# A change to a kernel

A Trainium2 kernel in raw Bass. Each change is traced through the code before it is run; then its result is given, and at the end why.

## The inputs

From the reference program:

~~~python
kernel_name = 'mk_macaron_d1_jaxref_r8_e4ce5d'
~~~

The reference program's inputs, by name, type and shape:

~~~text
L0_attn_x: float32 [2, 512, 256]
L0_attn_ln1_g: float32 [256]
L0_attn_ln1_b: float32 [256]
L0_attn_ln2_g: float32 [256]
L0_attn_ln2_b: float32 [256]
L0_attn_tm_decay: float32 [256]
L0_attn_tm_first: float32 [256]
L0_attn_tm_mk: float32 [1, 1, 256]
L0_attn_tm_mv: float32 [1, 1, 256]
L0_attn_tm_mr: float32 [1, 1, 256]
L0_attn_Wk: float32 [256, 256]
L0_attn_Wv: float32 [256, 256]
L0_attn_Wr: float32 [256, 256]
L0_attn_Wo: float32 [256, 256]
L0_attn_cm_mk: float32 [1, 1, 256]
L0_attn_cm_mr: float32 [1, 1, 256]
L0_attn_Wkey: float32 [1024, 256]
L0_attn_Wval: float32 [256, 1024]
L0_attn_Wcr: float32 [256, 256]
L0_ffn_router_w: float32 [8, 256]
L0_ffn_shared_gate: float32 [176, 256]
L0_ffn_shared_up: float32 [176, 256]
L0_ffn_shared_down: float32 [256, 176]
L0_ffn_w_gate: float32 [8, 176, 256]
L0_ffn_w_up: float32 [8, 176, 256]
L0_ffn_w_down: float32 [8, 256, 176]
~~~

## The kernel

This version passes the check below. Parts that the changes do not touch are left out, as marked.

~~~python
from contextlib import ExitStack
import concourse.bass as bass
import numpy as np
from concourse import mybir
B, S, H = 2, 512, 256
E, I, TOPK = 8, 176, 2
FF = 4 * H
P = 128
T = S // P
KH = H // P
EC = E * I // P
SC = 2
SR = I // SC
CC = EC + SC
MC = FF // P
GW = 104
ROUTER_AT = 96
LN_OF_PASS = [0, 1, 6, 7]
LN_OF_MIX = [2, 4]
LN_OF_CHAN = [3, 5]
BLOCK_OF_LN = [0, 1, 0, 0, 1, 1, 0, 1]
EPS = 1e-5
# ... lines 23 to 30 left out
def ring_steps():
    def experts(j, lo, hi):
        return [("expert", j, c) for c in range(lo, hi)]
    def shared(j, s):
        return [("shared", j, s)]
    def mix(w, b):
        return [(w, b, 0)]
    def key(b, lo, hi):
# ... lines 39 to 46 stand in the diff
            + experts(3, 0, 6) + shared(3, 1) + experts(3, 6, EC))
RING = ring_steps()
STEP = {step: n for n, step in enumerate(RING)}
ACT_READS = {"shared": 1, "expert": 1, "r": 2, "k": 0, "v": 0, "key": 2}
DVE_READS = {"shared": 1, "expert": 1, "r": 0, "k": 2, "v": 2, "key": 2}
def act_reads(n):
    return sum(ACT_READS[kind] + (kind == "shared" and i == 0) for kind, _, i in RING[:n + 1])
def dve_reads(n):
    return sum(DVE_READS[kind] for kind, _, _ in RING[:n + 1])
def macaron_kernel(nc, x_d, expert_gu_d, expert_down_d, shared_gu_d, shared_down_d,
                   rkv_d, wo_d, cr_d, key_d, val_d, vec_d, ident_d, tie_d, out_d):
# ... lines 58 to 60 left out
    with ctx:
        def sb(name, shape, dt=f32):
            return ctx.enter_context(nc.sbuf_tensor(name, shape, dt))
        def sem(name):
            return ctx.enter_context(nc.semaphore(name))
        expert_gu = sb("expert_gu", [P, EC, 2, KH, P], bf16)
        expert_down = sb("expert_down", [P, EC, H], bf16)
# ... lines 68 to 76 left out
        vec = sb("vec", [P, NVEC, KH])
        first_rel = sb("first_rel", [P, KH])
# ... lines 79 to 85 stand in the diff
        normed = sb("normed", [P, B, T, H])
        stats = sb("stats", [P, 8, T, 6])
# ... lines 88 to 93 stand in the diff
        hT = sb("hT", [P, KH, S + 1])
        delta = sb("delta", [P, KH, S])
        mixed = sb("mixed", [P, 3, KH, S])
        key_in = sb("key_in", [P, KH, S])
        cr_in = sb("cr_in", [P, KH, S])
        logitsT = sb("logitsT", [P, S])
        row_max = sb("row_max", [P, B, T])
        shifted = sb("shifted", [P, B, T, E])
        sig_neg = sb("sig_neg", [P, B, T, E])
        weight = sb("weight", [P, B, T, E])
        row_sum = sb("row_sum", [P, B, T])
        row_inv = sb("row_inv", [P, B, T])
# ... lines 106 to 108 left out
        comb = sb("comb", [P, T, E, 32], bf16)
        combT = sb("combT", [P, 2, S], bf16)
        sig_bf = sb("sig_bf", [P, 2, S], bf16)
        inner = sb("inner", [P, EC, S], bf16)
        shared_inner = sb("shared_inner", [SR, B, SC, S])
        ww_rel = sb("ww_rel", [P, KH, S])
        e2 = sb("e2", [P, KH, S])
        e2_inv = sb("e2_inv", [P, KH, S])
        sig_r = sb("sig_r", [P, KH, S])
        sig_cr = sb("sig_cr", [P, T, H])
        silu = sb("silu", [P, MC, S])
        key_stage = mixed[:, 0:2, :, :].rearrange("p a k s -> p (a k s)")
        shared_gu = sig_r[:].rearrange("p k s -> p (k s)")[:, 0:SC * 2 * KH * GW]
        comb_all = silu[:].rearrange("p m s -> p (m s)").bitcast(bf16)[:, 0:EC * S].rearrange("p (c s) -> p c s", s=S)
        sig_f = cr_in[0:SR]
        sig_key = inner[:, EC - 4:EC, :].rearrange("p c s -> p (c s)").bitcast(f32).rearrange("p (n s) -> p n s", s=S)
        rwkv = ww_rel
        bank = [ctx.enter_context(nc.psum_tensor(f"bank{n}", [P, S], f32)) for n in range(8)]
        OUT, TR = 4, 6
        def ring_bank(n, side):
            return bank[2 * side + n % 2]
        def tok(n, t):
# ... lines 131 to 137 stand in the diff
        GROUPS = [(0, 2), (2, 5), (5, 8), (8, 11)]
        gu_loaded = [sem(f"gu_loaded{n}") for n in range(len(GROUPS))]
# ... lines 140 to 146 left out
        consts_ready = sem("consts_ready")
        shared_lo_ready = sem("shared_lo_ready")
        bn_done = sem("bn_done")
# ... lines 150 to 164 stand in the diff
        key_in_ready = sem("key_in_ready")
        cr_in_ready = sem("cr_in_ready")
        key_in_lo_ready = sem("key_in_lo_ready")
        rwkv_ready = sem("rwkv_ready")
# ... lines 169 to 174 stand in the diff
        hT_copied = sem("hT_copied")
        exp_ready = sem("exp_ready")
        combT_ready = sem("combT_ready")
        act_read_ring = sem("act_read_ring")
        e2_ready = sem("e2_ready")
        key_in_hi_ready = sem("key_in_hi_ready")
# ... lines 181 to 186 stand in the diff
        key_w_lo_ready = sem("key_w_lo_ready")
        gain_ready = sem("gain_ready")
# ... lines 189 to 194 left out
        wo_made = sem("wo_made")
        cr_made = sem("cr_made")
# ... lines 197 to 209 stand in the diff
            sp.dma_start(key_stage, key_d).then_inc(key_loaded, 16)
            sp.dma_start(rkv_w[:, :, :, :], rkv_d).then_inc(rkv_loaded, 16)
            sp.dma_start(wo_w[:, :, :], wo_d).then_inc(wo_loaded, 16)
            sp.dma_start(cr_w[:, :, :], cr_d).then_inc(cr_loaded, 16)
            sp.dma_start(val_w[:, :, :], val_d).then_inc(val_loaded, 16)
            for b in range(B):
                for q in range(2):
                    sp.wait_ge(ffn_done, 2 * (2 + b) + q + 1)
                    sp.dma_start(out_d[b].rearrange("(t p) h -> p t h", p=P)[:, 2 * q:2 * q + 2, :],
                                 X1[:, b, 2 * q:2 * q + 2, :]).then_inc(stored, 16)
            sp.wait_ge(stored, 16 * 2 * B)
        @block.gpsimd
# ... lines 222 to 235 stand in the diff
                    pool.wait_ge(x12_ready, B)
                for c in range(lo, hi):
                    if j > 0:
                        pool.wait_ge(inner_ready, (j - 1) * EC + c + 1)
                    low, rows, high = expert_rows(c)
                    def row(e):
                        return combT[32 * (e % 4):32 * (e % 4) + 1, e // 4, :]
                    if high is not None:
                        g.partition_broadcast(comb_all[:, c, :], row(high)).then_inc(bcast_first, 1)
                        firsts[0] += 1
                        pool.wait_ge(bcast_first, firsts[0])
                        g.partition_broadcast(comb_all[0:rows, c, :], row(low),
                                              channels=rows).then_inc(bcast_ready, 1)
                    else:
                        g.partition_broadcast(comb_all[:, c, :], row(low)).then_inc(bcast_ready, 1)
                    pool.wait_ge(bcast_ready, j * EC + c + 1)
            def split_key_weights():
                pool.wait_ge(key_loaded, 16)
                kh, kl = (w[:, :, :].rearrange("p k m -> p (k m)") for w in (key_hi, key_lo))
                for n in range(4):
                    cols = slice(n * S, (n + 1) * S)
                    g.tensor_scalar(kh[:, cols], key_stage[:, cols], 1.0, None, ALU.mult).then_inc(key_w_hi_ready, 1)
                for n in range(4):
                    cols = slice(n * S, (n + 1) * S)
                    pool.wait_ge(key_w_hi_ready, n + 1)
                    g.tensor_tensor(kl[:, cols], key_stage[:, cols], kh[:, cols].bitcast(f32),
                                    ALU.subtract).then_inc(key_w_lo_ready, 1)
            def r_over_b(b):
                for k in range(KH):
                    pool.wait_ge(e2_ready, 4 * b + 2 * k + 2)
                    g.tensor_tensor(e2_inv[:, k, :], e2_inv[:, k, :], sig_r[:, k, :], ALU.mult).then_inc(gain_ready, 1)
# ... lines 267 to 273 stand in the diff
                if n == 0:
                    pool.wait_ge(half_ready, 1)
# ... lines 276 to 286 stand in the diff
            add_x1(0)
            r_over_b(1)
            inv_std(5)
            inv_std(6)
            add_x1(1)
# ... lines 292 to 297 stand in the diff
            a = nc.scalar.activation
            def filled(n, side):
                act.wait_ge(ring_filled, 2 * n + side + 1)
            def copy_actT(j):
                for k in range(KH):
                    act.wait_ge(transposed, KH * LN_OF_PASS[j] + k + 1)
                    a(actT_bf[:, j % 2, k, :], bank[TR + k][:, :], ACT.Copy).then_inc(actT_bf_ready, 1)
                for k in range(KH):
                    a(actT_hi[:, j % 2, k, :], bank[TR + k][:, :], ACT.Copy).then_inc(actT_copied, 1)
            def copy_hT(i, gain, offset):
                for k in range(KH):
                    act.wait_ge(transposed, KH * (i + 2) + k + 1)
                    if i in (1, 3):
                        act.wait_ge(mixed_ready, 3 * (i + 1))
                    if i == 2:
# ... lines 313 to 318 stand in the diff
                a(weight[:, j % 2], shifted[:, j % 2], ACT.Sigmoid).then_inc(exp_ready, 1)
            def copy_combT(j):
                act.wait_ge(combT_made, j + 1)
                if j:
                    act.wait_ge(bcast_ready, j * EC)
                a(combT[:].rearrange("p h s -> p (h s)"), bank[TR + 1][:, :].bitcast(bf16),
                  ACT.Copy).then_inc(combT_ready, 1)
            def expert(j, c):
                n = STEP["expert", j, c]
                filled(n, 0)
                a(sig_bf[:, n % 2, :], ring_bank(n, 0)[:, :], ACT.Sigmoid).then_inc(act_read_ring, 1)
            def shared(j, s):
                n = STEP["shared", j, s]
                filled(n, 0)
                if s == 0:
                    a(logitsT[ROUTER_AT:ROUTER_AT + E, :], ring_bank(n, 0)[ROUTER_AT:ROUTER_AT + E, :],
                      ACT.Copy).then_inc(act_read_ring, 1)
                a(sig_f[:, n % 2, :], ring_bank(n, 0)[0:SR, :], ACT.Sigmoid).then_inc(act_read_ring, 1)
# ... lines 337 to 343 left out
            def k_exp(b):
                n = STEP["k", b, 0]
                for k in range(KH):
                    act.wait_ge(dve_read_ring, dve_reads(n) - KH + k + 1)
                    a(e2[:, k, :], ww_rel[:, k, :], ACT.Exp).then_inc(e2_ready, 1)
                    a(e2_inv[:, k, :], ww_rel[:, k, :], ACT.Exp, scale=-1.0).then_inc(e2_ready, 1)
            def cr_sigmoid(b):
                for q in range(2):
# ... lines 352 to 354 left out
                    a(pair_of(sig_cr, q), bank[TR + q][:, :], ACT.Sigmoid).then_inc(sig_cr_ready, 1)
# ... lines 356 to 359 left out
            def key(b, i):
                n = STEP["key", b, i]
                if (b, i) > (0, 0):
                    last = STEP[("key", b, i - 1) if i else ("key", b - 1, MC // 2 - 1)]
                    act.wait_ge(dve_read_ring, dve_reads(last))
# ... lines 365 to 370 left out
            def experts(j, lo, hi):
                for c in range(lo, hi):
                    expert(j, c)
# ... lines 374 to 403 stand in the diff
            key(0, 3)
# ... lines 405 to 415 left out
            experts(2, 0, 4)
            shared(2, 1)
            experts(2, 4, 7)
# ... lines 419 to 426 stand in the diff
            experts(3, 6, EC)
        @block.vector
        def _(dve):
# ... lines 430 to 433 left out
            def take_stats(q, src, tiles=range(T)):
                b = BLOCK_OF_LN[q]
                for t in tiles:
                    v.bn_stats(stats[:, q, t, :], src[:, b, t, :]).then_inc(bn_done, 1)
                for t in tiles:
# ... lines 439 to 462 stand in the diff
                    v.tensor_tensor(actT_lo[:, j % 2, k, :], bank[TR + k][:, :],
                                    actT_hi[:, j % 2, k, :].bitcast(f32), ALU.subtract).then_inc(actT_lo_ready, 1)
            def shift_logits(j):
                b = j % 2
                dve.wait_ge(logits_made, j + 1)
                logits = bank[TR][:, 0:T * E].rearrange("p (t e) -> p t e", e=E)
                v.tensor_reduce(row_max[:, b, :], logits, AX.X, ALU.max).then_inc(max_ready, 1)
                dve.wait_ge(max_ready, j + 1)
                v.tensor_tensor(shifted[:, b], logits, row_max[:, b, :].unsqueeze(2).broadcast_to([P, T, E]),
                                ALU.subtract).then_inc(shift_ready, 1)
            def combine_weights(j, lo, hi):
                b = j % 2
                w = weight[:, b]
                for part in range(lo, hi):
                    if part == 0:
                        dve.wait_ge(exp_ready, j + 1)
                        v.reciprocal(sig_neg[:, b], sig_neg[:, b]).then_inc(soft_step, 1)
                        continue
                    dve.wait_ge(soft_step, (PARTS - 1) * j + part)
                    if part == 1:
                        v.tensor_tensor(w, w, sig_neg[:, b], ALU.mult).then_inc(soft_step, 1)
                    if part == 2:
                        v.tensor_reduce(row_sum[:, b, :], w, AX.X, ALU.add).then_inc(soft_step, 1)
                    if part == 3:
                        v.reciprocal(row_inv[:, b, :], row_sum[:, b, :]).then_inc(soft_step, 1)
                    if part == 4:
                        v.tensor_tensor(w, w, row_inv[:, b, :].unsqueeze(2).broadcast_to([P, T, E]),
                                        ALU.mult).then_inc(soft_step, 1)
                    if part == 5:
                        v.tensor_tensor(pair[:, :, :, :], w.unsqueeze(2).broadcast_to([P, T, E, E]),
                                        w.unsqueeze(3).broadcast_to([P, T, E, E]), ALU.subtract).then_inc(soft_step, 1)
                    if part == 6:
                        v.tensor_tensor(beats[:, :, :, :], pair[:, :, :, :],
                                        tie[:, :, :].unsqueeze(1).broadcast_to([P, T, E, E]),
                                        ALU.is_ge).then_inc(soft_step, 1)
                    if part == 7:
                        v.tensor_reduce(rank[:, :, :], beats[:, :, :, :], AX.X, ALU.add).then_inc(soft_step, 1)
                    if part == 8:
                        if j:
                            dve.wait_ge(combT_made, j)
                        v.scalar_tensor_tensor(comb[:, :, :, 0], rank[:, :, :], float(TOPK), w,
                                               ALU.is_lt, ALU.mult).then_inc(comb_ready, 1)
            def expert(j, c):
                n = STEP["expert", j, c]
                dve.wait_ge(act_read_ring, act_reads(n))
                filled(n, 1)
                v.tensor_tensor(inner[:, c, :], sig_bf[:, n % 2, :], ring_bank(n, 1)[:, :],
                                ALU.mult).then_inc(dve_read_ring, 1)
            def shared(j, s):
                n = STEP["shared", j, s]
                dve.wait_ge(act_read_ring, act_reads(n))
                filled(n, 1)
                v.tensor_tensor(shared_inner[:, j % 2, s, :], sig_f[:, n % 2, :], ring_bank(n, 1)[0:SR, :],
                                ALU.mult).then_inc(dve_read_ring, 1)
            def times_comb(j, lo, hi=None):
                for c in range(lo, lo + 1 if hi is None else hi):
                    dve.wait_ge(bcast_ready, j * EC + c + 1)
                    dve.wait_ge(dve_read_ring, dve_reads(STEP["expert", j, c]))
                    v.tensor_tensor(inner[:, c, :], inner[:, c, :], comb_all[:, c, :], ALU.mult).then_inc(inner_ready, 1)
# ... lines 522 to 535 stand in the diff
                    deltas[0] += 1
                    dve.wait_ge(hT_copied, deltas[0])
                    v.tensor_tensor(delta[:, k, :], hT[:, k, 1:S + 1], hT[:, k, 0:S], ALU.subtract).then_inc(delta_ready, 1)
            def mix_into(dst, m, k):
                return v.scalar_tensor_tensor(dst, delta[:, k, :], vec[:, m, k:k + 1], hT[:, k, 0:S], ALU.mult, ALU.add)
            def mix(b, w):
                if b == 0 and w == 0:
                    dve.wait_ge(key_w_lo_ready, 4)
                if b:
                    dve.wait_ge(ring_filled, 2 * STEP["rkv"[w], b - 1, 0] + 2)
                for k in range(KH):
                    dve.wait_ge(delta_ready, KH * 2 * b + k + 1)
                    mix_into(mixed[:, w, k, :], (MIX_R, MIX_K, MIX_V)[w], k).then_inc(mixed_ready, 1)
            def key_part(b):
# ... lines 550 to 552 left out
                for k in range(KH):
                    filled(n, k)
                    v.tensor_scalar(ww_rel[:, k, :], ring_bank(n, k)[:, :], first_rel[:, k:k + 1], 0.0,
                                    ALU.add, ALU.min).then_inc(dve_read_ring, 1)
            def wkv_part(b):
                n = STEP["v", b, 0]
                for k in range(KH):
                    filled(n, k)
                    dve.wait_ge(e2_ready, 4 * b + 2 * k + 1)
                    v.tensor_tensor(e2[:, k, :], e2[:, k, :], ring_bank(n, k)[:, :], ALU.mult).then_inc(dve_read_ring, 1)
                for k in range(KH):
                    dve.wait_ge(dve_read_ring, dve_reads(n) - KH + k + 1)
                    dve.wait_ge(gain_ready, KH * b + k + 1)
                    v.tensor_tensor(rwkv[:, k, :], e2[:, k, :], e2_inv[:, k, :], ALU.mult).then_inc(rwkv_ready, 1)
            def add_time_mix(b):
                for q in range(2):
                    dve.wait_ge(wo_made, 2 * b + q + 1)
                    dve.wait_ge(n2_ready, T * (b + 1))
                    v.tensor_tensor(pair_of(X2[:, b], q), bank[TR + q][:, :], pair_of(X2[:, b], q),
# ... lines 572 to 577 stand in the diff
                    mix_into(key_in[:, k, :], CMIX_K, k).then_inc(key_in_ready, 1)
# ... lines 579 to 584 left out
            def split_key_in(b):
                for k in range(KH):
                    dve.wait_ge(key_in_hi_ready, KH * b + k + 1)
                    v.tensor_tensor(actT_lo[:, b, k, :], key_in[:, k, :], actT_hi[:, b, k, :].bitcast(f32),
                                    ALU.subtract).then_inc(key_in_lo_ready, 1)
            def key_silu(b, i):
                n = STEP["key", b, i]
                for side in range(2):
# ... lines 593 to 598 left out
                    v.tensor_tensor(silu[:, m, :], sig_key[:, side, :], ring_bank(n, side)[:, :],
                                    ALU.mult).then_inc(dve_read_ring, 1)
            def finish_chan(b, q):
                dve.wait_ge(val_made, 2 * b + q + 1)
                dve.wait_ge(sig_cr_ready, 2 * b + q + 1)
                s = pair_of(sig_cr, q)
                v.tensor_tensor(s, s, bank[OUT + q][:, :], ALU.mult).then_inc(y_ready, 1)
                dve.wait_ge(y_ready, 2 * b + q + 1)
                dve.wait_ge(x12_ready, b + 1)
# ... lines 608 to 627 stand in the diff
            v.tensor_tensor(shared_gu_lo[:].rearrange("p s g k m -> p (s g k m)"), shared_gu,
                            shared_gu_hi[:].rearrange("p s g k m -> p (s g k m)").bitcast(f32),
                            ALU.subtract).then_inc(shared_lo_ready, 1)
            dve.wait_ge(consts_ready, 5)
            norm(1, X)
# ... lines 633 to 642 stand in the diff
            shared(0, 1)
            combine_weights(0, 6, PARTS)
            experts(0, 5, 7)
# ... lines 646 to 693 stand in the diff
            mix(1, 1)
            mix(1, 2)
            key_part(1)
# ... lines 697 to 703 stand in the diff
            mix_cr(1)
            mix_key(1)
# ... lines 706 to 712 stand in the diff
            key_silu(1, 2)
# ... lines 714 to 717 left out
            combine_weights(2, 0, PARTS)
            finish_chan(1, 0)
# ... lines 720 to 726 stand in the diff
            experts(2, 4, 7)
            split_actT(3)
# ... lines 729 to 740 stand in the diff
            finish_ffn(2, 1)
            experts(3, 0, 6)
            shared(3, 1)
            times_comb(3, 0, 3)
            for c in range(6, EC):
                expert(3, c)
                times_comb(3, c - 3)
            times_comb(3, 8, EC)
            finish_ffn(3, 0)
            finish_ffn(3, 1)
        @block.tensor
        def _(pe):
            mm = nc.tensor.matmul
# ... lines 754 to 759 left out
            def transpose_ln(q):
                b = BLOCK_OF_LN[q]
# ... lines 762 to 768 left out
                for k in range(KH):
                    for t in range(T):
                        if k == 0:
                            pe.wait_ge(normed_ready, T * q + t + 1)
                        last = nc.tensor.transpose(bank[TR + k][:, t * P:(t + 1) * P],
                                                   normed[:, b, t, k * P:(k + 1) * P], ident[:, :])
                    last.then_inc(transposed, 1)
            def transpose_logits(j):
# ... lines 777 to 779 left out
                for t in range(T):
                    last = nc.tensor.transpose(bank[TR][:, t * E:(t + 1) * E], logitsT[rows, t * P:(t + 1) * P],
                                               ident[rows, rows])
                last.then_inc(logits_made, 1)
            def transpose_comb(j):
                pe.wait_ge(comb_ready, j + 1)
                out = bank[TR + 1][:, :].bitcast(bf16)
                for h in range(2):
                    for t in range(T):
                        src = comb[:, t, 4 * h:4 * h + 4, :].rearrange("p e c -> p (e c)")
                        last = nc.tensor.transpose(out[:, h * S + t * P:h * S + (t + 1) * P], src, ident_bf[:, :])
                last.then_inc(combT_made, 1)
            def split_product(out, w_hi, w_lo, x_hi, x_lo):
                for k in range(KH):
                    for i, (w, x) in enumerate(((w_hi, x_hi), (w_hi, x_lo), (w_lo, x_hi))):
                        last = mm(out, w(k), x(k), start=(k == 0 and i == 0), stop=(k == KH - 1 and i == 2))
                return last
            def expert(j, c):
                n = STEP["expert", j, c]
                ring_free(n)
                if j == 0 and c in [lo for lo, _ in GROUPS]:
                    pe.wait_ge(gu_loaded[[lo for lo, _ in GROUPS].index(c)], 16)
                pe.wait_ge(actT_bf_ready, KH * (j + 1))
                for side in range(2):
                    for k in range(KH):
                        last = mm(ring_bank(n, side)[:, :], expert_gu[:, c, side, k, :], actT_bf[:, j % 2, k, :],
                                  start=(k == 0), stop=(k == KH - 1))
                    last.then_inc(ring_filled, 1)
            def shared(j, s):
                n = STEP["shared", j, s]
                ring_free(n)
                pe.wait_ge(actT_lo_ready, KH * (j + 1))
                for side in range(2):
                    rows = GW if (s, side) == (0, 0) else SR
                    split_product(ring_bank(n, side)[0:rows, :],
                                  lambda k: shared_gu_hi[:, s, side, k, 0:rows], lambda k: shared_gu_lo[:, s, side, k, 0:rows],
                                  lambda k: actT_hi[:, j % 2, k, :], lambda k: actT_lo[:, j % 2, k, :],
                                  ).then_inc(ring_filled, 1)
# ... lines 818 to 824 stand in the diff
                        pe.wait_ge(down_loaded, 16)
                        pe.wait_ge(shared_down_loaded, 16)
                    pe.wait_ge(dve_read_ring, dve_reads(STEP["shared", j, 1]))
                for t in (2 * q, 2 * q + 1):
                    cols = slice(t * P, (t + 1) * P)
                    for s in range(SC):
                        mm(tok(OUT, t), shared_inner[:, j % 2, s, cols], shared_down[:, s, :], start=(s == 0), stop=False)
                    for c in range(EC):
                        if t == 0:
                            pe.wait_ge(inner_ready, j * EC + c + 1)
                        last = mm(tok(OUT, t), inner[:, c, cols], expert_down[:, c, :], start=False, stop=(c == EC - 1))
                last.then_inc(down_made, 1)
            def rkv(w, b):
# ... lines 838 to 842 left out
                for m in range(KH):
                    for k in range(KH):
                        last = mm(ring_bank(n, m)[:, :], rkv_w[:, w, k, m * P:(m + 1) * P], mixed[:, w, k, :],
                                  start=(k == 0), stop=(k == KH - 1))
                    last.then_inc(ring_filled, 1)
            def project_out(b):
# ... lines 849 to 852 left out
                for t in range(T):
                    for k in range(KH):
                        last = mm(tok(TR, t), rwkv[:, k, t * P:(t + 1) * P], wo_w[:, k, :],
                                  start=(k == 0), stop=(k == KH - 1))
                    if t % 2:
                        last.then_inc(wo_made, 1)
            def chan_r(b):
# ... lines 860 to 863 left out
                for t in range(T):
                    for k in range(KH):
                        last = mm(tok(TR, t), cr_in[:, k, t * P:(t + 1) * P], cr_w[:, k, :],
                                  start=(k == 0), stop=(k == KH - 1))
                    if t % 2:
                        last.then_inc(cr_made, 1)
            def key(b, i):
# ... lines 871 to 875 left out
                for side in range(2):
                    ms = slice((2 * i + side) * P, (2 * i + side + 1) * P)
                    split_product(ring_bank(n, side)[:, :], lambda k: key_hi[:, k, ms], lambda k: key_lo[:, k, ms],
                                  lambda k: actT_hi[:, b, k, :], lambda k: actT_lo[:, b, k, :]).then_inc(ring_filled, 1)
            def value(b, i):
                for m in (2 * i, 2 * i + 1):
                    pe.wait_ge(dve_read_ring, dve_reads(STEP["key", b, i]) - 1 + m % 2)
# ... lines 883 to 889 stand in the diff
                        last = mm(tok(OUT, t), silu[:, m, t * P:(t + 1) * P], val_w[:, m, :],
                                  start=(m == 0 and t % 2 == 0), stop=(m == MC - 1), skip_group_check=True)
                        if m == MC - 1 and t == 1:
                            last.then_inc(val_made, 1)
                    last.then_inc(val_made if m == MC - 1 else val_step, 1)
# ... lines 895 to 901 stand in the diff
            shared(0, 0)
            expert(0, 2)
# ... lines 904 to 913 stand in the diff
            expert(0, 8)
            transpose_logits(1)
            experts(0, 9, EC)
# ... lines 917 to 935 stand in the diff
            value(0, 0)
# ... lines 937 to 979 left out
def kernel(**inputs):
# ... lines 981 to 985 left out
    down = a["ffn_w_down"].transpose(0, 2, 1).reshape(EC, P, H).transpose(1, 0, 2)
# ... lines 987 to 1016 left out
~~~

## The check

Each version is built for the chip and then run in the instruction-level simulator with its race detector on. The run must end, and the outputs must be finite and agree with the reference within bounds. A version can fail by a data race, a semaphore race, a deadlock, NaN or inf, wrong values, a read of memory that it has not written, or a refusal by the build. The simulator fills memory that was never written with NaN and refuses most reads of bytes that still belong to an earlier tile.

## Change 1, to the kernel above

~~~diff
--- before.py
+++ after.py
@@ -39,8 +39,7 @@
         return [("key", b, i) for i in range(lo, hi)]
     return (experts(0, 0, 2) + shared(0, 0) + experts(0, 2, 5) + shared(0, 1) + experts(0, 5, 8) + shared(1, 0)
             + experts(0, 8, EC)
-            + experts(1, 0, 9) + mix("r", 0) + experts(1, 9, 10) + mix("k", 0) + experts(1, 10, EC) + mix("v", 0)
-            + shared(1, 1)
+            + experts(1, 0, 9) + shared(1, 1) + mix("r", 0) + experts(1, 9, 10) + mix("k", 0) + experts(1, 10, EC) + mix("v", 0)
             + key(0, 0, 2) + mix("r", 1) + mix("k", 1) + mix("v", 1) + key(0, 2, 4)
             + key(1, 0, 4) + shared(2, 0)
             + experts(2, 0, 4) + shared(2, 1) + experts(2, 4, 8) + shared(3, 0) + experts(2, 8, EC)
@@ -79,7 +78,7 @@
         ident = sb("ident", [P, P])
         ident_bf = sb("ident_bf", [P, P], bf16)
         tie = sb("tie", [P, E, E])
-        minus_half = sb("minus_half", [P, 2, T])
+        minus_half = sb("minus_half", [P, T])
         X = sb("X", [P, B, T, H])
         X1 = sb("X1", [P, B, T, H])
         X2 = sb("X2", [P, B, T, H])
@@ -88,6 +87,7 @@
         mv = sb("mv", [P, 8, T, 2])
         var_eps = sb("var_eps", [P, 8, 2, T])
         rstd = sb("rstd", [P, 8, 2, T])
+        offset = sb("offset", [P, B, T])
         actT_hi = sb("actT_hi", [P, B, KH, S], f32r)
         actT_lo = sb("actT_lo", [P, B, KH, S], f32r)
         actT_bf = sb("actT_bf", [P, B, KH, S], bf16)
@@ -131,7 +131,9 @@
             return bank[n + t // 2][:, (t % 2) * H:(t % 2 + 1) * H]
         def pair_of(buf, q):
             return buf[:, 2 * q:2 * q + 2, :].rearrange("p t h -> p (t h)")
-        x_loaded = [sem(f"x_loaded{b}") for b in range(B)]
+        x0_loaded = [sem(f"x0_loaded{h}") for h in range(2)]
+        x1_loaded = sem("x1_loaded")
+        ident_loaded = sem("ident_loaded")
         consts_loaded = sem("consts_loaded")
         shared_loaded = sem("shared_loaded")
         shared_down_loaded = sem("shared_down_loaded")
@@ -150,15 +152,14 @@
         aggr_done = sem("aggr_done")
         var_ready = sem("var_ready")
         normed_ready = sem("normed_ready")
-        n2_ready = sem("n2_ready")
         actT_lo_ready = sem("actT_lo_ready")
+        offset_ready = sem("offset_ready")
         max_ready = sem("max_ready")
         shift_ready = sem("shift_ready")
         soft_step = sem("soft_step")
         comb_ready = sem("comb_ready")
         dve_read_ring = sem("dve_read_ring")
         inner_ready = sem("inner_ready")
-        ffn_sum = sem("ffn_sum")
         ffn_done = sem("ffn_done")
         delta_ready = sem("delta_ready")
         mixed_ready = sem("mixed_ready")
@@ -169,6 +170,7 @@
         x2_ready = sem("x2_ready")
         y_ready = sem("y_ready")
         chan_done = sem("chan_done")
+        n2_ready = sem("n2_ready")
         shared_hi_ready = sem("shared_hi_ready")
         actT_bf_ready = sem("actT_bf_ready")
         actT_copied = sem("actT_copied")
@@ -181,6 +183,9 @@
         sig_cr_ready = sem("sig_cr_ready")
         half_ready = sem("half_ready")
         rstd_ready = sem("rstd_ready")
+        inner_rstd_ready = sem("inner_rstd_ready")
+        halved = sem("halved")
+        half_residual_ready = sem("half_residual_ready")
         bcast_first = sem("bcast_first")
         bcast_ready = sem("bcast_ready")
         key_w_hi_ready = sem("key_w_hi_ready")
@@ -197,13 +202,15 @@
         val_step = sem("val_step")
         val_made = sem("val_made")
         block = ctx.enter_context(nc.Block())
+        def x_half(b, h):
+            return x_d[b].rearrange("(t p) h -> p t h", p=P)[:, 2 * h:2 * h + 2, :]
         @block.sync
         def _(sp):
-            for t in range(T):
-                sp.dma_start(X[:, 0, t, :], x_d[0, t * P:(t + 1) * P, :]).then_inc(x_loaded[0], 16)
-            sp.dma_start(X[:, 1, :, :], x_d[1].rearrange("(t p) h -> p t h", p=P)).then_inc(x_loaded[1], 16)
+            for h in range(2):
+                sp.dma_start(X[:, 0, 2 * h:2 * h + 2, :], x_half(0, h)).then_inc(x0_loaded[h], 16)
+            sp.dma_start(ident[:, :], ident_d).then_inc(ident_loaded, 16)
             sp.dma_start(shared_gu, shared_gu_d).then_inc(shared_loaded, 16)
-            sp.dma_start(ident[:, :], ident_d).then_inc(consts_loaded, 16)
+            sp.dma_start(X[:, 1, :, :], x_d[1].rearrange("(t p) h -> p t h", p=P)).then_inc(x1_loaded, 16)
             sp.dma_start(vec[:, :, :], vec_d).then_inc(consts_loaded, 16)
             sp.dma_start(tie[:, :, :], tie_d).then_inc(consts_loaded, 16)
             sp.dma_start(shared_down[:, :, :], shared_down_d).then_inc(shared_down_loaded, 16)
@@ -222,14 +229,27 @@
         def _(pool):
             g = nc.gpsimd
             def inv_std(q):
-                n = 2 if q in LN_OF_MIX else 1
-                pool.wait_ge(var_ready, q + 1)
-                g.tensor_tensor(rstd[:, q, 0:n, :], var_eps[:, q, 0:n, :], minus_half[:, 0:n, :],
-                                ALU.pow).then_inc(rstd_ready, 1)
+                for h in range(2):
+                    tiles = slice(2 * h, 2 * h + 2)
+                    pool.wait_ge(var_ready, 2 * q + h + 1)
+                    g.tensor_tensor(rstd[:, q, 0, tiles], var_eps[:, q, 0, tiles], minus_half[:, tiles],
+                                    ALU.pow).then_inc(rstd_ready, 1)
+                if q in LN_OF_MIX:
+                    g.tensor_tensor(rstd[:, q, 1, :], var_eps[:, q, 1, :], minus_half[:, :],
+                                    ALU.pow).then_inc(inner_rstd_ready, 1)
+            def half_residual(j):
+                b = j % 2
+                for h in range(2):
+                    pool.wait_ge(normed_ready, T * LN_OF_PASS[j] + 2 * h + 2)
+                    g.tensor_scalar(pair_of(X1[:, b], h), pair_of(normed[:, b], h), 0.5, None,
+                                    ALU.mult).then_inc(halved, 1)
+                    pool.wait_ge(halved, 2 * j + h + 1)
+                    g.tensor_tensor(pair_of(X[:, b], h), pair_of(X1[:, b], h), pair_of(X[:, b], h),
+                                    ALU.add).then_inc(half_residual_ready, 1)
             firsts = [0]
             def broadcast_comb(j, lo, hi, norms):
                 pool.wait_ge(combT_ready, j + 1)
-                pool.wait_ge(rstd_ready, norms)
+                pool.wait_ge(rstd_ready, 2 * norms)
                 if j == 1:
                     pool.wait_ge(key_w_lo_ready, 4)
                 if j == 2:
@@ -267,7 +287,7 @@
             def add_x1(b):
                 pool.wait_ge(normed_ready, T * (LN_OF_CHAN[b] + 1))
                 g.tensor_tensor(X2[:, b], X1[:, b], X2[:, b], ALU.add).then_inc(x12_ready, 1)
-            g.memset(minus_half[:, :, :], -0.5).then_inc(half_ready, 1)
+            g.memset(minus_half[:, :], -0.5).then_inc(half_ready, 1)
             for n, (lo, hi) in enumerate(GROUPS):
                 g.dma_start(expert_gu[:, lo:hi].rearrange("p c g k m -> p (c g k m)"),
                             expert_gu_d[:, lo:hi].rearrange("p c g k m -> p (c g k m)")).then_inc(gu_loaded[n], 16)
@@ -276,11 +296,12 @@
                     inv_std(0)
             g.dma_start(expert_down[:, :, :], expert_down_d).then_inc(down_loaded, 16)
             inv_std(1)
+            half_residual(0)
+            half_residual(1)
             broadcast_comb(0, 0, EC, norms=2)
             split_key_weights()
-            broadcast_comb(1, 0, 4, norms=2)
             inv_std(2)
-            broadcast_comb(1, 4, EC, norms=3)
+            broadcast_comb(1, 0, EC, norms=3)
             r_over_b(0)
             inv_std(3)
             inv_std(4)
@@ -292,6 +313,8 @@
             broadcast_comb(2, 0, 2, norms=7)
             inv_std(7)
             broadcast_comb(2, 2, EC, norms=8)
+            half_residual(2)
+            half_residual(3)
             broadcast_comb(3, 0, EC, norms=8)
         @block.scalar
         def _(act):
@@ -313,6 +336,12 @@
                         act.wait_ge(cr_in_ready, KH)
                     a(hT[:, k, 1:S + 1], bank[TR + k][:, :], ACT.Identity, bias=vec[:, offset, k:k + 1],
                       scale=vec[:, gain, k:k + 1]).then_inc(hT_copied, 1)
+            def keep_inner_norm(q):
+                b = BLOCK_OF_LN[q]
+                act.wait_ge(offset_ready, b + 1)
+                for t in range(T):
+                    a(X2[:, b, t, :], X1[:, b, t, :], ACT.Identity, bias=offset[:, b, t:t + 1],
+                      scale=rstd[:, q, 1, t:t + 1]).then_inc(n2_ready, 1)
             def exp_logits(j):
                 act.wait_ge(shift_ready, j + 1)
                 a(sig_neg[:, j % 2], shifted[:, j % 2], ACT.Sigmoid, scale=-1.0)
@@ -374,30 +403,34 @@
             copy_actT(0)
             experts(0, 0, 2)
             shared(0, 0)
+            experts(0, 2, 4)
             exp_logits(0)
-            experts(0, 2, 5)
+            expert(0, 4)
             shared(0, 1)
+            experts(0, 5, 7)
             copy_combT(0)
-            experts(0, 5, 7)
             copy_actT(1)
             expert(0, 7)
             shared(1, 0)
+            experts(0, 8, 10)
             exp_logits(1)
-            experts(0, 8, EC)
+            expert(0, 10)
             copy_combT(1)
-            experts(1, 0, 7)
+            experts(1, 0, 5)
             copy_hT(0, G1, B1)
-            experts(1, 7, 9)
+            experts(1, 5, 9)
+            shared(1, 1)
             r_sigmoid(0)
             experts(1, 9, EC)
             k_exp(0)
-            shared(1, 1)
+            keep_inner_norm(2)
             copy_hT(1, G2, B2)
             round_key_in(0)
             cr_sigmoid(0)
             key(0, 0)
             key(0, 1)
             copy_hT(2, G1, B1)
+            keep_inner_norm(4)
             r_sigmoid(1)
             k_exp(1)
             key(0, 2)
@@ -419,8 +452,9 @@
             copy_actT(3)
             expert(2, 7)
             shared(3, 0)
+            experts(2, 8, 10)
             exp_logits(3)
-            experts(2, 8, EC)
+            expert(2, 10)
             copy_combT(3)
             experts(3, 0, 6)
             shared(3, 1)
@@ -439,24 +473,31 @@
                     dve.wait_ge(bn_done, T * q + t + 1)
                     v.bn_aggr(mv[:, q, t, :], stats[:, q, t, :]).then_inc(aggr_done, 1)
             def finish_stats(q):
-                dve.wait_ge(aggr_done, T * (q + 1))
-                var = mv[:, q, :, 1]
-                last = v.tensor_scalar(var_eps[:, q, 0, :], var, EPS, None, ALU.add)
+                for h in range(2):
+                    finish_half(q, h)
+            def finish_half(q, h):
+                tiles = slice(2 * h, 2 * h + 2)
+                dve.wait_ge(aggr_done, T * q + 2 * h + 2)
+                var = mv[:, q, tiles, 1]
                 if q in LN_OF_MIX:
-                    last = v.tensor_scalar(var_eps[:, q, 1, :], var, 1.0 + EPS, EPS * EPS, ALU.mult, ALU.add)
-                last.then_inc(var_ready, 1)
+                    v.tensor_scalar(var_eps[:, q, 1, tiles], var, EPS, None, ALU.add)
+                    v.tensor_scalar(var_eps[:, q, 0, tiles], var, 1.0 + EPS, EPS * EPS,
+                                    ALU.mult, ALU.add).then_inc(var_ready, 1)
+                else:
+                    v.tensor_scalar(var_eps[:, q, 0, tiles], var, EPS, None, ALU.add).then_inc(var_ready, 1)
+            def norm_half(q, src, h):
+                b = BLOCK_OF_LN[q]
+                dve.wait_ge(rstd_ready, 2 * q + h + 1)
+                for t in (2 * h, 2 * h + 1):
+                    v.tensor_scalar(normed[:, b, t, :], src[:, b, t, :], mv[:, q, t, 0:1], rstd[:, q, 0, t:t + 1],
+                                    ALU.subtract, ALU.mult).then_inc(normed_ready, 1)
             def norm(q, src):
-                b = BLOCK_OF_LN[q]
-                outer = 1 if q in LN_OF_MIX else 0
-                dve.wait_ge(rstd_ready, q + 1)
-                for t in range(T):
-                    v.tensor_scalar(normed[:, b, t, :], src[:, b, t, :], mv[:, q, t, 0:1], rstd[:, q, outer, t:t + 1],
-                                    ALU.subtract, ALU.mult).then_inc(normed_ready, 1)
-            def keep_inner_norm(q):
-                b = BLOCK_OF_LN[q]
-                for t in range(T):
-                    v.tensor_scalar(X2[:, b, t, :], X1[:, b, t, :], mv[:, q, t, 0:1], rstd[:, q, 0, t:t + 1],
-                                    ALU.subtract, ALU.mult).then_inc(n2_ready, 1)
+                for h in range(2):
+                    norm_half(q, src, h)
+            def inner_offset(q):
+                dve.wait_ge(inner_rstd_ready, LN_OF_MIX.index(q) + 1)
+                v.scalar_tensor_tensor(offset[:, BLOCK_OF_LN[q], :], mv[:, q, :, 0], -1.0, rstd[:, q, 1, :],
+                                       ALU.mult, ALU.mult).then_inc(offset_ready, 1)
             def split_actT(j):
                 for k in range(KH):
                     dve.wait_ge(actT_copied, KH * j + k + 1)
@@ -522,14 +563,13 @@
             def finish_ffn(j, q):
                 b = j % 2
                 dve.wait_ge(down_made, 2 * j + q + 1)
-                v.tensor_tensor(pair_of(normed[:, b], q), bank[OUT + q][:, :], pair_of(normed[:, b], q),
-                                ALU.add).then_inc(ffn_sum, 1)
-                dve.wait_ge(ffn_sum, 2 * j + q + 1)
-                v.scalar_tensor_tensor(pair_of(X1[:, b], q), pair_of(normed[:, b], q), 0.5,
+                dve.wait_ge(half_residual_ready, 2 * j + q + 1)
+                v.scalar_tensor_tensor(pair_of(X1[:, b], q), bank[OUT + q][:, :], 0.5,
                                        pair_of(X[:, b], q), ALU.mult, ALU.add).then_inc(ffn_done, 1)
-                dve.wait_ge(ffn_done, 2 * j + q + 1)
                 if j < 2:
+                    dve.wait_ge(ffn_done, 2 * j + q + 1)
                     take_stats(LN_OF_MIX[j], X1, (2 * q, 2 * q + 1))
+                    finish_half(LN_OF_MIX[j], q)
             deltas = [0]
             def take_delta():
                 for k in range(KH):
@@ -572,6 +612,7 @@
                                     ALU.add).then_inc(x2_ready, 1)
                     dve.wait_ge(x2_ready, 2 * b + q + 1)
                     take_stats(LN_OF_CHAN[b], X2, (2 * q, 2 * q + 1))
+                    finish_half(LN_OF_CHAN[b], q)
             def mix_key(b):
                 for k in range(KH):
                     dve.wait_ge(delta_ready, KH * (2 * b + 1) + k + 1)
@@ -608,20 +649,23 @@
                 v.tensor_tensor(pair_of(X[:, b], q), s, pair_of(X2[:, b], q), ALU.add).then_inc(chan_done, 1)
                 dve.wait_ge(chan_done, 2 * b + q + 1)
                 take_stats(LN_OF_PASS[2 + b], X, (2 * q, 2 * q + 1))
+                finish_half(LN_OF_PASS[2 + b], q)
             def experts(j, lo, hi):
                 for c in range(lo, hi):
                     expert(j, c)
             v.memset(comb[:].rearrange("p t e c -> p (t e c)").bitcast(mybir.dt.uint32), 0).then_inc(consts_ready, 1)
             for k in range(KH):
                 v.memset(hT[:, k, 0:1], 0.0).then_inc(consts_ready, 1)
-            dve.wait_ge(x_loaded[0], 16 * T)
-            take_stats(0, X)
-            finish_stats(0)
-            dve.wait_ge(x_loaded[1], 16)
+            for h in range(2):
+                dve.wait_ge(x0_loaded[h], 16)
+                take_stats(0, X, (2 * h, 2 * h + 1))
+                finish_half(0, h)
+            norm(0, X)
+            dve.wait_ge(x1_loaded, 16)
             take_stats(1, X)
             finish_stats(1)
-            norm(0, X)
-            dve.wait_ge(consts_loaded, 48)
+            dve.wait_ge(consts_loaded, 32)
+            dve.wait_ge(ident_loaded, 16)
             v.tensor_copy(ident_bf[:, :], ident[:, :]).then_inc(consts_ready, 1)
             v.tensor_scalar(first_rel[:, :], vec[:, FIRST, :], -NO_HISTORY, None, ALU.add).then_inc(consts_ready, 1)
             dve.wait_ge(shared_hi_ready, 1)
@@ -633,10 +677,10 @@
             split_actT(0)
             experts(0, 0, 2)
             shared(0, 0)
+            expert(0, 2)
             shift_logits(0)
-            expert(0, 2)
+            expert(0, 3)
             combine_weights(0, 0, 2)
-            expert(0, 3)
             combine_weights(0, 2, 4)
             expert(0, 4)
             combine_weights(0, 4, 6)
@@ -646,48 +690,51 @@
             split_actT(1)
             expert(0, 7)
             shared(1, 0)
-            times_comb(0, 0, 2)
+            expert(0, 8)
             shift_logits(1)
-            expert(0, 8)
+            times_comb(0, 0)
+            expert(0, 9)
+            times_comb(0, 1)
+            combine_weights(1, 0, 2)
+            expert(0, 10)
+            combine_weights(1, 2, 3)
             times_comb(0, 2)
-            combine_weights(1, 0, 1)
-            expert(0, 9)
-            combine_weights(1, 1, 3)
-            expert(0, 10)
             times_comb(0, 3, EC)
             combine_weights(1, 3, PARTS)
             finish_ffn(0, 0)
+            expert(1, 0)
+            norm_half(2, X1, 0)
             finish_ffn(0, 1)
-            finish_stats(2)
-            experts(1, 0, 3)
-            norm(2, X1)
-            experts(1, 3, 8)
+            experts(1, 1, 3)
+            norm_half(2, X1, 1)
+            inner_offset(2)
+            experts(1, 3, 6)
             take_delta()
+            expert(1, 6)
             mix(0, 0)
+            expert(1, 7)
+            mix(0, 1)
             expert(1, 8)
-            mix(0, 1)
+            shared(1, 1)
+            mix(0, 2)
+            times_comb(1, 0, 4)
             expert(1, 9)
-            mix(0, 2)
+            times_comb(1, 4, 7)
             key_part(0)
             expert(1, 10)
-            times_comb(1, 0, 5)
+            times_comb(1, 7, EC)
             wkv_part(0)
-            shared(1, 1)
-            keep_inner_norm(2)
-            times_comb(1, 5, EC)
             add_time_mix(0)
-            finish_stats(3)
             norm(3, X2)
             finish_ffn(1, 0)
+            finish_ffn(1, 1)
             take_delta()
             mix_cr(0)
             mix_key(0)
             split_key_in(0)
-            finish_ffn(1, 1)
-            finish_stats(4)
             key_silu(0, 0)
             norm(4, X1)
-            keep_inner_norm(4)
+            inner_offset(4)
             key_silu(0, 1)
             take_delta()
             mix(1, 0)
@@ -697,7 +744,6 @@
             wkv_part(1)
             key_silu(0, 2)
             add_time_mix(1)
-            finish_stats(5)
             key_silu(0, 3)
             norm(5, X2)
             take_delta()
@@ -706,7 +752,6 @@
             split_key_in(1)
             finish_chan(0, 0)
             finish_chan(0, 1)
-            finish_stats(6)
             key_silu(1, 0)
             norm(6, X)
             key_silu(1, 1)
@@ -720,7 +765,6 @@
             expert(2, 0)
             finish_chan(1, 1)
             expert(2, 1)
-            finish_stats(7)
             experts(2, 2, 4)
             norm(7, X)
             shared(2, 1)
@@ -729,12 +773,12 @@
             expert(2, 7)
             shared(3, 0)
             times_comb(2, 0, 2)
+            expert(2, 8)
             shift_logits(3)
-            expert(2, 8)
-            combine_weights(3, 0, 1)
             expert(2, 9)
-            combine_weights(3, 1, 3)
+            combine_weights(3, 0, 2)
             expert(2, 10)
+            combine_weights(3, 2, 3)
             times_comb(2, 2, EC)
             combine_weights(3, 3, PARTS)
             finish_ffn(2, 0)
@@ -818,7 +862,7 @@
             def down(j, q):
                 if q == 0:
                     if j in (1, 3):
-                        pe.wait_ge(ffn_sum, 2 * j)
+                        pe.wait_ge(ffn_done, 2 * j)
                     if j == 2:
                         pe.wait_ge(y_ready, 2 * B)
                     if j == 0:
@@ -883,7 +927,7 @@
                     if m == 0:
                         if b == 0:
                             pe.wait_ge(val_loaded, 16)
-                            pe.wait_ge(ffn_sum, 4)
+                            pe.wait_ge(ffn_done, 4)
                         else:
                             pe.wait_ge(y_ready, 2)
                     for t in range(T):
@@ -895,7 +939,11 @@
             def experts(j, lo, hi):
                 for c in range(lo, hi):
                     expert(j, c)
-            pe.wait_ge(consts_loaded, 48)
+            pe.wait_ge(consts_ready, 1)
+            zeros = comb[:].rearrange("p t e c -> p (t e c)")
+            for _ in range(10):
+                mm(bank[0][:, :], zeros[:, 0:P], zeros[:, 0:S], start=True, stop=True)
+            pe.wait_ge(ident_loaded, 16)
             transpose_ln(0)
             experts(0, 0, 2)
             pe.wait_ge(shared_lo_ready, 1)
@@ -904,10 +952,9 @@
             transpose_logits(0)
             experts(0, 3, 5)
             shared(0, 1)
-            expert(0, 5)
+            experts(0, 5, 7)
             pe.wait_ge(consts_ready, 5)
             transpose_comb(0)
-            expert(0, 6)
             transpose_ln(1)
             expert(0, 7)
             shared(1, 0)
@@ -917,19 +964,19 @@
             down(0, 0)
             transpose_comb(1)
             down(0, 1)
-            experts(1, 0, 7)
+            experts(1, 0, 5)
             transpose_ln(2)
-            experts(1, 7, 9)
+            experts(1, 5, 9)
+            shared(1, 1)
             rkv(0, 0)
             expert(1, 9)
             rkv(1, 0)
             expert(1, 10)
             rkv(2, 0)
-            shared(1, 1)
+            down(1, 0)
             project_out(0)
-            down(1, 0)
+            down(1, 1)
             transpose_ln(3)
-            down(1, 1)
             chan_r(0)
             key(0, 0)
             key(0, 1)
~~~

### Trace

1. Hunks in order.
   - RING moves `shared(1, 1)` ahead of `mix("r", 0)`.
   - `minus_half` becomes [P, T], and `offset` [P, B, T] is new.
   - `x_loaded` splits into `x0_loaded[h]` and `x1_loaded`, and `ident_loaded` is new.
   - `ffn_sum` goes. `offset_ready`, `inner_rstd_ready`, `halved` and `half_residual_ready` come.
   - SP loads X block 0 in halves and reorders its DMAs.
   - Pool `inv_std` runs per half and gains `half_residual`; `broadcast_comb(1, ...)` runs whole after `inv_std(2)`.
   - ACT takes over `keep_inner_norm` and gets a new order.
   - DVE gets `finish_half`, `norm_half`, `inner_offset`, a new `finish_ffn` and a new order.
   - PE waits on `ffn_done` where it waited on `ffn_sum`, gains ten zero matmuls, and reorders `transpose_comb(0)`, `transpose_ln(2)`, `shared(1,1)`, `down(1,*)` and `project_out(0)`.

2. Ring order. The numbering is `experts(1,0,9)` n=14..22, shared(1,1) 23, r 24, expert 9 25, k 26, expert 10 27, v 28, key(0,0) 29.
   - PE: `experts(1, 5, 9)`, `shared(1, 1)`, `rkv(0, 0)`, expert 9, `rkv(1, 0)`, expert 10, `rkv(2, 0)`. This matches.
   - ACT: shared, `r_sigmoid(0)`, experts 9 and 10. The k and v steps have zero ACT reads, so the late `k_exp(0)` does not disturb `act_reads`.
   - DVE: expert 8, shared, expert 9, `key_part(0)`, expert 10, `wkv_part(0)`; r has zero DVE reads.
   - All three agree. The body of `ring_free` is left out; it is driven by the same counts.
   - `sig_f` slot for n=23 is 1.

3. Loads. Each `x0_loaded[h]` has one DMA, so 16 means landed. `consts_loaded` now has vec and tie, total 32, and DVE waits 32 and `ident_loaded` 16. PE uses `ident` after `ident_loaded`. ACT reads `vec` in `copy_hT`, behind `transposed`, behind `normed_ready` from DVE after its 32 wait. No printed wait for 48 remains.

4. Stat counts. Does `2 * q + h + 1` follow the real order of increments?
   - DVE emits q=0 (1,2), q=1 (3,4), then `finish_ffn(0,0)`, `(0,1)` q=2 (5,6).
   - `add_time_mix(0)` gives q=3 (7,8), `finish_ffn(1,*)` q=4 (9,10), `add_time_mix(1)` q=5 (11,12), and `finish_chan` q=6 and 7 (13..16).
   - `aggr_done` for q=2, h=0 waits 10: eight earlier plus tiles 0 and 1. For q=7, h=1 it waits 32.
   - Only DVE increments these, so no foreign increment can meet a wait. Pool runs `inv_std` 0..7 in order, so `rstd_ready` 2q+h+1 also holds.

5. The mix slots. `var_eps[:, q, 1, tiles]` carries no increment; the following slot-0 write increments `var_ready`. VectorE is strict FIFO by the Trainium skill's PSUM page, and the increment sits on the later instruction's completion, so Pool sees both after `2 * q + 2`. The values: slot 0 is now var·(1+EPS)+EPS², used by `norm`; slot 1 is var+EPS, used by `keep_inner_norm`. The old outer and inner roles are swapped consistently at every printed use.

6. The inner norm on ACT. `offset` = −mean·rstd, so X1·rstd + offset equals the old (X1−mean)·rstd.
   - `rstd[:, q, 1]` is written by Pool with `inner_rstd_ready`; DVE waits 1 for q=2 and 2 for q=4, then increments `offset_ready`; ACT waits b+1.
   - X1 reaches ACT through the same chain, since DVE waited `ffn_done` before the stats.
   - `copy_hT` has a parameter named `offset`, local to it; the buffer is untouched.
   - Operands are [P,1] bias and scale, which ACTIVATE takes as pointers.
   - `add_time_mix` waits `n2_ready` T·(b+1) before touching X2.

7. `half_residual`. For j=0, h=0 Pool waits `normed_ready` 2, writes X1=0.5·normed, waits `halved` 1, writes X += X1. Then `finish_ffn` computes 0.5·down + X, equal to the old 0.5·(down+normed)+X.
   - X readers: bn_stats and `norm` finished before `normed_ready`.
   - normed readers: `norm_half(2, X1, 0)` overwrites normed[0, 0:2] after `finish_ffn(0,0)` waited `half_residual_ready` 1; half 1 follows the wait for 2. PE's transposes of q=0 were consumed before `split_actT(0)`.
   - For j=2 it waits 26, 24 being the earlier norms. X1[:,0] has earlier readers `norm`, ACT and `add_x1(0)`; `broadcast_comb(2)` waits `x12_ready` B first, and norm(6) follows `finish_chan`, which needs the rest.
   - For j=3 it waits 30 and 32, from `norm(7, X)`, ahead of `finish_ffn(2,0)` on DVE.
   - The scalar_tensor_tensor has one PSUM input.

8. Deadlock around pass 0 and 1.
   - Pool reaches `broadcast_comb(0)` after normed 8, which of Pool's own work needs nothing past `inv_std(1)`.
   - `inv_std(2)` needs `finish_ffn(0,1)`, which needs down(0,*), needing broadcasts already issued. `broadcast_comb(1)` after it needs j=0 `inner_ready`, complete by then.
   - DVE `expert(1,0)` sits between the two finishes: PE gets there after `down(0,1)`, which follows `transpose_comb(1)`, whose `comb_ready` 2 comes earlier on DVE.
   - PE `transpose_ln(2)` after expert(1,4) needs `norm_half(2,..,1)`, which DVE issues after expert(1,2). ACT `copy_hT(0)` precedes its expert 5, and DVE needs expert 5 only after the norm.
   - `exp_logits(0)` follows ACT expert 3; DVE shifts before expert 3 and combines after it. For j=1 and j=3 the same shape holds at experts 8 and 9.

9. Pass 1 tail. `down(1,0)` waits `inner_ready` 22: `times_comb(1, 7, EC)` precedes `wkv_part(0)` on DVE. `project_out(0)` then needs `rwkv_ready`, from `wkv_part(0)`, whose `gain_ready` Pool supplies after its broadcasts. `add_time_mix(0)` needs `keep_inner_norm(2)`, which ACT reaches after `k_exp(0)`. `finish_ffn(1,1)` needs `down(1,1)`, before `transpose_ln(3)`, and `take_delta` follows. No cycle. `down(1,*)` waits `ffn_done` 2 before reusing banks 4 and 5; `value` waits 4; `down(3)` waits 6.

10. TR banks. Some guards (lines 762–768, 849–852) are left out. For `transpose_ln(2)`, bank 7 was read by `copy_combT(1)`, ahead of ACT's experts(1,0..) whose filled sigmoids must be read before PE can refill the ring. `transpose_ln(3)` waits normed from `norm(3)`, after `add_time_mix(0)` read banks 6 and 7.

11. Zero matmuls. `consts_ready` 1 is the comb memset, first on DVE's queue and the only engine incrementing it in print. comb is 1024 bf16 per partition, so 0:512 is in bounds; bank 0 gets 512 fp32. DVE later rewrites comb after waiting `ring_filled`, which PE increments behind these matmuls in program order. `expert(0,0)` restarts bank 0 with `start=True`.

12. Space and build. The tensors' sizes grow by a net 16 bytes a partition, and semaphores net five more; no operand breaks an engine rule.

13. No fault was found. The riskiest new access is Pool's overwrite of X and X1 in `half_residual`, closed by `pool.wait_ge(normed_ready, ...)` and `dve.wait_ge(half_residual_ready, 2 * j + q + 1)`. Remaining doubt lies in the left-out guards. The forecast is a pass.

Verdict before the run: it passes the check (chance of passing: 88 in 100).

### Result

The version passed the check.

## Why change 1 passed

A near version deadlocked:

~~~text
DeadlockException: Deadlock detected!
simulate(): machine quiescent with 21 timeline(s) still parked — deadlock:
  core 0 I-1904: parked on SemWait { wait: SyncWait { sync_type: semaphore, id: 139, ant_name: Some("x2_ready"), wait_mode: sem_ge_imm, wait_value: Some(2), wait_reg: None }, receive_overhead_ns: 12 }
  core 0 I-218: parked on SemWait { wait: SyncWait { sync_type: semaphore, id: 122, ant_name: Some("var_ready"), wait_mode: sem_ge_imm, wait_value: Some(7), wait_reg: None }, receive_overhead_ns: 35 }
[cut]
~~~

From that version to this one:

~~~diff
--- before.py
+++ after.py
@@ -725,7 +725,7 @@
             times_comb(1, 7, EC)
             wkv_part(0)
-            finish_ffn(1, 0)
             add_time_mix(0)
             norm(3, X2)
+            finish_ffn(1, 0)
             finish_ffn(1, 1)
             take_delta()
~~~

The easiest place to break was the DVE issue order of `add_time_mix(0)` and `finish_ffn(1, 0)`. Both call `take_stats`, which waits on one running count: `dve.wait_ge(bn_done, T * q + t + 1)`. That wait assumes that every lower-numbered norm has already issued its statistics. The rule comes from the code: only earlier DVE instructions raise `bn_done`.

In this version `add_time_mix(0)` (q=3) comes first, then `norm(3, X2)`, then `finish_ffn(1, 0)` (q=4). Sixteen increments plus two reach 18, which covers the waits for 17 and 18.

The near version ran `finish_ffn(1, 0)` first. Twelve increments plus its own two make 14, below its wait for `T * 4 + 0 + 1` = 17, so DVE stops inside its own program before `add_time_mix(0)`.

The message fits. `var_ready` 7 is Pool's `inv_std(3)`, first half, which `finish_half(3, 0)` would release. `x2_ready` 2 comes from `add_time_mix(0)`; its waiter is likely another engine, in left-out lines. The cut message does not show the `bn_done` wait. In the earlier passing kernel `add_time_mix(0)` also stood ahead of `finish_ffn(1, 0)`.

On a chip. No chip run of this version is shown, and a pass in the simulator leaves that open.

The trace in hindsight. The forecast was right. Step 4 decided it: it follows the increments in issue order, q=2, then `add_time_mix(0)` q=3, then `finish_ffn(1,*)` q=4. Its waits of 10 and 32 recount correctly, and the same order keeps `bn_done` satisfied, though that semaphore is not named.

Recounted and correct: ring numbers 14 to 29, `normed_ready` waits 26, 30 and 32, `inner_ready` 22, 16 bytes of tensor sizes, five semaphores.

Step 10 and part of step 2 (`ring_free`, the body of `mix_cr`) rested on left-out lines. The result settles those doubts for the simulator only. Step 13 named `half_residual` as the riskiest access; the near run shows the DVE order was a tighter spot.

To carry over. When statistics blocks sharing one cumulative semaphore are reordered on an engine, recount each wait from the increments issued before it: a block whose number is ahead of its turn waits for increments queued behind it.
